# A change to a kernel

A Trainium2 kernel in raw Bass for eight cores. Each change is traced through the code before it is run; then its result is given, and at the end why.

## The inputs

From the reference program:

~~~python
kernel_name = 'mk_seq_preln_d1_jaxref_1024_a17713'
def setup_inputs(seed: int = 0):
    np.random.seed(seed)
    _w = jnp.asarray
    def _L0_attn_setup():
        import jax, jax.numpy as jnp
        import numpy as np
        import math
        N_HEADS = 16
        def _rope_tables(seq_len, head_dim):
            pos = jnp.arange(seq_len, dtype=jnp.float32)
            freqs = jnp.exp(jnp.arange(0, head_dim, 2, dtype=jnp.float32) * (-math.log(10000.0) / head_dim))
            angles = pos[:, None] * freqs[None, :]
            cos_emb = jnp.zeros((seq_len, head_dim), jnp.float32).at[:, 0::2].set(jnp.cos(angles))
            sin_emb = jnp.zeros((seq_len, head_dim), jnp.float32).at[:, 1::2].set(jnp.sin(angles))
            return (cos_emb, sin_emb)
        key = jax.random.key(seed)
        ks = jax.random.split(key, 5)
        B, S, D = (2, 2048, 1024)
        scale = 1.0 / math.sqrt(D)
        return {'x': jax.random.normal(ks[0], (B, S, D), jnp.float32), 'Wq': jax.random.normal(ks[1], (D, D), jnp.float32) * scale, 'Wk': jax.random.normal(ks[2], (D, D), jnp.float32) * scale, 'Wv': jax.random.normal(ks[3], (D, D), jnp.float32) * scale, 'Wo': jax.random.normal(ks[4], (D, D), jnp.float32) * scale}
    _L0_attn_in = _L0_attn_setup()
    def _L0_ffn_setup():
        import jax, jax.numpy as jnp
        import numpy as np
        EPS = 1e-05
        def rmsnorm(x):
            return x * jax.lax.rsqrt(jnp.mean(x * x, axis=-1, keepdims=True) + EPS)
        def act_quant(x):
            scale = 127.0 / jnp.clip(jnp.max(jnp.abs(x), axis=-1, keepdims=True), 1e-05)
            q = jnp.clip(jnp.round(x * scale), -128.0, 127.0) / scale
            return x + jax.lax.stop_gradient(q - x)
        def weight_quant(w):
            scale = 1.0 / jnp.clip(jnp.mean(jnp.abs(w)), 1e-05)
            q = jnp.clip(jnp.round(w * scale), -1.0, 1.0) / scale
            return w + jax.lax.stop_gradient(q - w)
        def bitlinear(x, w, b):
            xq = act_quant(rmsnorm(x))
            wq = weight_quant(w)
            return jnp.einsum('bsd,fd->bsf', xq, wq) + b
        key = jax.random.key(seed)
        k0, k1, k2 = jax.random.split(key, 3)
        B, S, D, F = (2, 8192, 1024, 4096)
        x = jax.random.normal(k0, (B, S, D), dtype=jnp.float32)
        w1 = jax.random.normal(k1, (F, D), dtype=jnp.float32) * (1.0 / np.sqrt(D))
        b1 = jnp.zeros((F,), dtype=jnp.float32)
        w2 = jax.random.normal(k2, (D, F), dtype=jnp.float32) * (1.0 / np.sqrt(F))
        b2 = jnp.zeros((D,), dtype=jnp.float32)
        return {'x': x, 'w1': w1, 'b1': b1, 'w2': w2, 'b2': b2}
    _L0_ffn_in = _L0_ffn_setup()
    _d = {
        "L0_attn_x": _L0_attn_in["x"],
        "L0_attn_Wq": _L0_attn_in["Wq"],
        "L0_attn_Wk": _L0_attn_in["Wk"],
        "L0_attn_Wv": _L0_attn_in["Wv"],
        "L0_attn_Wo": _L0_attn_in["Wo"],
        "L0_ffn_w1": _L0_ffn_in["w1"],
        "L0_ffn_b1": _L0_ffn_in["b1"],
        "L0_ffn_w2": _L0_ffn_in["w2"],
        "L0_ffn_b2": _L0_ffn_in["b2"],
    }
    _x0 = _d["L0_attn_x"]
    _d["L0_attn_x"] = jax.random.normal(jax.random.fold_in(jax.random.key(seed), 1), (4, 4096, 1024), dtype=_x0.dtype)
    del _x0
    return _d
~~~

## The kernel

This version passes the check below. Parts that the changes do not touch are left out, as marked.

~~~python
import math
from contextlib import ExitStack
import numpy as np
import concourse.bass as bass
import concourse.mybir as mybir
from concourse.bass_utils import run_bass_kernel_spmd
F32 = mybir.dt.float32
BF16 = mybir.dt.bfloat16
F16 = mybir.dt.float16
F8 = mybir.dt.float8e4
AF = mybir.ActivationFunctionType
ALU = mybir.AluOpType
AX = mybir.AxisListType.X
B, S, D, FF = 4, 4096, 1024, 4096
TQ = S // 2
NDC = D // 128
NP = 8
NTB = S // 512
NQB = TQ // 512
NKT = S // 128
NBLK = NQB * NP
NIT = NBLK * NKT
NTT = TQ // 128
EPS = 1e-5
RND = 1536.0
SCALE = 0.125
NE = 6
NKC = 9
# ... lines 29 to 40 stand in the diff
        self.slot_step = {}
# ... lines 42 to 47 stand in the diff
        self.rows_out(NTT - 1)
    def share(self, step):
        return RATE + {1: SHIFT, 2: -SHIFT}.get(step % (NKT // 2), 0.0)
    def new_slot(self, kind, t, i, n, cost):
        self.slot[(kind, t, i)] = len(self.slot)
        if self.step < NSTEP:
            for _ in range(n):
                if self.free > 0:
                    self.free -= 1
                    self.burst[self.step] += 1
                    continue
                while self.credit <= 0:
                    self.step += 1
                    self.credit += self.share(self.step)
                if self.step >= NSTEP:
                    return
                self.ops[self.step] += 1
                self.credit -= cost
            self.slot_step[(kind, t, i)] = self.step
# ... lines 67 to 72 stand in the diff
    def rows_out(self, t):
        for hf in range(2):
            self.new_slot("f2", t, hf, 32, 1.0)
    def rows_in(self, t, lo, hi):
        for fc in range(lo, hi):
            self.new_slot("f1", t, fc, 8, 1.0)
    def wo(self, t):
        for hf in range(2):
            self.new_slot("wo", t, hf, 8, 1.0)
    def one_block(self, fb):
        self.not_before((fb + 1) * STEPS + WO_STEP)
        t0 = 4 * fb
        self.wo(t0)
        self.ln[(fb, 0)] = self.step + 2
        if fb == NQB - 1:
            return self.last_block()
# ... lines 89 to 109 stand in the diff
                self.turn(t - 1)
            self.rows_in(t, 4, 8)
            if t + 1 < NTT:
                self.new_slot("t1", t + 1, 0, 8, TR_COST)
            self.rows_out(t - 1)
        self.turn(NTT - 1)
PLAN = Plan()
def build_nc():
    nc = bass.Bass("TRN2", target_bir_lowering=False)
    def din(name, shape):
        return nc.dram_tensor(name, shape, F32, kind="ExternalInput").ap()
# ... lines 121 to 124 left out
    woT = din("woT", [D, D])
    w1T = din("w1T", [D, FF])
    w2T = din("w2T", [FF, D])
    b1r = din("b1r", [1, FF])
    b2r = din("b2r", [1, D])
# ... lines 130 to 133 left out
    y_out = nc.dram_tensor("y", [TQ, D], F32, kind="ExternalOutput").ap()
    kscr = nc.dram_tensor("kscr", [16, 2, 32, S], BF16).ap()
    qscr = nc.dram_tensor("qscr", [16, 2, 32, TQ], BF16).ap()
    vscr = nc.dram_tensor("vscr", [NP, 128, NKT, 128], BF16).ap()
    woscr = nc.dram_tensor("woscr", [D, D], BF16).ap()
    st_all = ExitStack()
    with st_all:
        def mk(stack, name, shape, dtype=F32):
            return stack.enter_context(nc.sbuf_tensor(name, shape, dtype))
        SEMS = [
            "sBAR", "dEYF", "dEYB", "dEYE", "dWk", "dWq", "dWv0", "dWv1", "dCS0",
            "dCS1", "dCS2", "dWOS",
            "dXa0", "dXa1", "dXa2", "dXa3", "dXa4", "dXa5", "dXa6", "dXa7",
            "dA0", "dA1", "dA2", "dA3", "aW1", "vST", "aR", "vZ", "gZ", "pZT", "aZT", "pKQ", "vKR",
            "aKS", "pN", "vN", "pV", "aVE", "dKS0", "dKS1", "dKS2", "dKS3", "dKS4",
# ... lines 149 to 156 stand in the diff
        SM = {n: st_all.enter_context(nc.semaphore(n)) for n in SEMS}
        eye_f = mk(st_all, "eye_f", [128, 128])
        eye_b = mk(st_all, "eye_b", [128, 128], BF16)
        eye_h = mk(st_all, "eye_h", [128, 128], F16)
        ones_f = mk(st_all, "ones_f", [128, 128])
        ones_b = mk(st_all, "ones_b", [128, 32], BF16)
        negG = mk(st_all, "negG", [128, NP])
# ... lines 164 to 189 left out
        Vp = [mk(st_all, "Vp0", [128, NKT, 128], BF16)]
# ... lines 191 to 204 left out
        vst = [mk(st_A, f"vst{i}", [128, NP, 4, 128], BF16) for i in range(NVS)]
# ... lines 206 to 223 left out
        KQ = []
        for kind in ("k", "q"):
            for i in range(4):
                KQ.append((0, kind, i))
# ... lines 228 to 233 left out
        def v_unit(v):
            tb, r = divmod(v, 8)
# ... lines 236 to 238 left out
        def kv_pair(e, b, sem):
            qb, m = divmod(b, NP)
            e.dma_start(out=Kp[b % 2][:],
                        in_=kscr[2 * m:2 * m + 2].rearrange(
                            "h a f s -> (h a f) s")).then_inc(sem, 16)
            e.dma_start(out=Qp[b % 2][:],
                        in_=qscr[2 * m:2 * m + 2, :, :,
                                 qb * 512:(qb + 1) * 512].rearrange(
                            "h a f s -> (h a f) s")).then_inc(sem, 16)
        @block.sync
        def _(e):
            def load_rot(lo, hi, sem):
                e.dma_start(out=cos_s[:, lo:hi], in_=cosT[:, lo:hi]
                            ).then_inc(sem, 16)
                e.dma_start(out=sin_s[:, lo:hi], in_=sinT[:, lo:hi]
                            ).then_inc(sem, 16)
            def store_kq(n):
                tb, kind, i = KQ[n]
                scr = kscr if kind == "k" else qscr
# ... lines 258 to 264 left out
            def store_v(tb, m, sem):
                e.dma_start(out=vscr[m, :, 4 * tb:4 * tb + 4, :],
                            in_=vst[tb % NVS][:, m, :, :]).then_inc(sem, 16)
# ... lines 268 to 284 left out
            for tb in range(1, NTB):
# ... lines 286 to 288 left out
                for i in range(slots):
# ... lines 290 to 293 left out
                    for m in range(NP)[3 * i:3 * i + 3] if slots > 1 else range(NP):
# ... lines 295 to 300 left out
            e.dma_start(out=Vp[0][:, NKT - 4:NKT, :],
                        in_=vscr[0, :, NKT - 4:NKT, :]
                        ).then_inc(SM["dV7"], 16)
            e.wait_ge(SM["aVE"], 8 * NTB)
            for m in range(4, NP):
                store_v(NTB - 1, m, VSEM[1])
            e.wait_ge(VSEM[1], 16 * (NP * 2 + NP - 1))
        @block.gpsimd
        def _(e):
            def load_w(src, dst, sem):
                for hf in range(2):
                    e.dma_start(
                        out=dst[:, 4 * hf:4 * hf + 4, :],
                        in_=src[hf * 512:(hf + 1) * 512, :].rearrange(
                            "(c p) f -> p c f", p=128)).then_inc(sem, 16)
# ... lines 316 to 319 left out
            for hf in range(2):
                e.dma_start(
                    out=wv_b[:, :, hf * 512:(hf + 1) * 512],
                    in_=wvT[:, hf * 512:(hf + 1) * 512].rearrange(
                        "(c p) f -> p c f", p=128)
# ... lines 325 to 330 stand in the diff
                e.tensor_scalar(zb[t % 2][:], xs[t % 8][:],
                                mv[t % 4][:, 0:1], rs[t % 4][:, 0:1],
                                ALU.subtract, ALU.mult
# ... lines 334 to 337 left out
            for i in range(NVS):
                e.wait_ge(VSEM[i], 16 * NP * len(range(i, NTB - 1, NVS)))
            e.dma_start(out=Vp[0][:, 0:NKT - 4, :],
                        in_=vscr[0, :, 0:NKT - 4, :]).then_inc(SM["dP1"], 16)
        @block.vector
        def _(e):
# ... lines 344 to 348 left out
            e.memset(nrnd[:], -RND)
            e.drain().then_inc(SM["vG"], 1)
            def stats(t):
                if t >= NKT:
# ... lines 353 to 362 left out
            def rot(n):
                tb, kind, i = KQ[n]
# ... lines 365 to 367 left out
                elif n == 8:
                    e.wait_ge(SM["dCS1"], 32)
                elif tb == 4:
# ... lines 371 to 374 left out
                e.tensor_tensor(kcs[n % NKC][:, 0, :], bank(n % 2),
                                cos_s[:, sl], ALU.mult)
                e.tensor_tensor(kcs[n % NKC][:, 1, :], bank(n % 2),
                                sin_s[:, sl], ALU.mult
                                ).then_inc(SM["vKR"], 1)
            def normmax(n):
                tb, kind, i = KQ[n]
                dst = knm if kind == "k" else qnm
                e.wait_ge(SM["pN"], n + 1)
                e.reduce_max(dst[:, i, tb:tb + 1], bank(4 + n % 2), axis=AX
                             ).then_inc(SM["vN"], 1)
            def norm_rows0(t):
# ... lines 387 to 389 left out
                e.tensor_scalar(zb[t % 2][:], xs[t][:], mv[t][:, 0:1],
                                rs[t][:, 0:1], ALU.subtract, ALU.mult
# ... lines 392 to 404 left out
            for n in range(8, NKQ):
                tb, kind, i = KQ[n]
                normmax(n - 3)
                rot(n)
                if kind == "k":
# ... lines 410 to 413 left out
            e.reduce_max(kqm[:, 0:4], knm[:], axis=AX)
            e.reduce_max(kqm[:, 4:8], qnm[:], axis=AX)
            e.wait_ge(SM["aW1"], 32)
            e.reduce_sum(w1s1[:], w1sum[:], axis=AX)
            e.drain().then_inc(SM["vG"], 1)
            e.wait_ge(SM["pG"], 1)
            e.reduce_max(g44[:], PS[0:4, 0:256].rearrange(
                "p (a b) -> p a b", b=64), axis=AX)
# ... lines 422 to 437 left out
        def _(e):
# ... lines 439 to 465 left out
            def evac_v(v):
                tb, i, hf = v_unit(v)
                e.wait_ge(SM["pV"], v + 1)
                if v % 8 == 0 and tb >= NVS:
                    e.wait_ge(VSEM[tb % NVS], 16 * NP * (tb // NVS))
# ... lines 471 to 547 left out
        def _(e):
# ... lines 549 to 566 left out
            def proj_kq(n):
                tb, kind, i = KQ[n]
                w = wk_b if kind == "k" else wq_b
                if n in (0, 4):
                    e.wait_ge(SM["dWk" if kind == "k" else "dWq"], 32)
# ... lines 572 to 657 left out
        w2q = mk(st_all, "w2q", [128, 32, D], F8)
        Vp.append(mk(st_all, "Vp1", [128, NKT, 128], BF16))
        Et = [mk(st_all, f"Et{i}", [128, 1024], BF16) for i in range(NE)]
# ... lines 661 to 667 stand in the diff
        b1b = mk(st_all, "b1b", [128, FF])
        b2b = mk(st_all, "b2b", [128, D])
        Dn = mk(st_all, "Dn", [128, 512])
        Cn = mk(st_all, "Cn", [128, 512])
        Tn = mk(st_all, "Tn", [128, 512])
        wgt = mk(st_all, "wgt", [128, 1024], BF16)
        w2sum = mk(st_all, "w2sum", [128, 32])
# ... lines 675 to 679 left out
        s1c = mk(st_all, "s1c", [128, 4])
        k1c = mk(st_all, "k1c", [128, 4])
# ... lines 682 to 686 left out
        s2a = mk(st_all, "s2a", [128, 1])
        mx1 = mk(st_all, "mx1", [128, 1])
        rr = mk(st_all, "rr", [128, 1])
# ... lines 690 to 698 stand in the diff
        def cV(b):
            return bank(6 if b < NP and b % 2 else 4)
        def cD(b):
            return bank(7 if b < NP and b % 2 else 5)
        SLOT = PLAN.slot
        K0 = SLOT[("wo", NTT - 4, 0)]
        TAIL_BANKS = [6 + K0 % 2, 6 + (K0 + 1) % 2, 0, 1, 2, 3, 4, 5]
        TAIL = range(NTT - 4, NTT)
        DONE = {}
        n_act = 0
        for (kind, t, i), k in SLOT.items():
            if kind == "t2" and t in TAIL:
                n_act += 1
                DONE[k] = (SM["aX"], n_act)
# ... lines 713 to 734 stand in the diff
        @block.sync
        def _(e):
            def load_kvq(b):
                if b >= 2:
                    e.wait_ge(SM["pSC"], NKT * (b - 1))
                kv_pair(e, b, DK[b % 2])
                if b >= 2:
                    e.wait_ge(SM["pAV"], NKT * (b - 1))
                e.dma_start(out=Vp[b % 2][:], in_=vscr[b % NP]
# ... lines 744 to 750 stand in the diff
                e.dma_start(out=wo_v.rearrange("p (c f) -> p c f", f=1024)
# ... lines 752 to 812 stand in the diff
                    e.dma_start(out=y1[t % NY][:],
                                in_=x_tm[t * 128:(t + 1) * 128, :]
                                ).then_inc(YL[t % NY], 16)
            def store_y(t):
                e.wait_ge(SM["vOUT"], t + 1)
# ... lines 818 to 824 stand in the diff
                                ).then_inc(SM["gB2"], 1)
                if t >= 1:
                    store_y(t - 1)
# ... lines 828 to 830 left out
            for i in range(NY):
                e.wait_ge(YS[i], 16 * len(range(i, NTT, NY)))
        @block.tensor
        def _(e):
            def score(it):
                b, j = divmod(it, NKT)
# ... lines 837 to 839 left out
                elif j == 0:
# ... lines 841 to 850 left out
            def values(it):
                b, j = divmod(it, NKT)
                E = Et[it % NE]
                if it == 0:
                    e.wait_ge(SM["dP1"], 16)
                elif j == 0:
                    e.wait_ge(DV[b % 2], 16 * ((b + 1) // 2))
                if j == 0:
                    if b >= 2:
                        e.wait_ge(SM["vEV"], b - 1 if b <= NP else b)
                    if b == 4:
                        e.wait_ge(SM["vW2s"], 2)
                e.wait_ge(SM["aEX"], it + 1)
                if it == NKT - 4:
                    e.wait_ge(SM["dV7"], 16)
                for r in range(4):
                    e.matmul(cV(b)[32 * r:32 * r + 32, :],
                             Vp[b % 2][:, j, 32 * r:32 * r + 32],
                             E[:, 512 * (r // 2):512 * (r // 2) + 512],
                             start=(j == 0), stop=(j == NKT - 1),
                             tile_position=(0, 32 * r), skip_group_check=True)
            def sums(it):
                b, j = divmod(it, NKT)
                for r in range(4):
                    E = Et[(it + r % 2) % NE]
                    mm = e.matmul(cD(b)[32 * r:32 * r + 32, :], ones_b[:],
                                  E[:, 512 * (r // 2):512 * (r // 2) + 512],
                                  start=(j == 0), stop=(j == NKT - 2),
# ... lines 879 to 882 left out
            def wait_slot(k):
                if 2 <= k < K0 + 2:
                    e.wait_ge(*DONE[k - 2])
                if k >= K0 + 8:
                    e.wait_ge(*DONE[k - 8])
            def side():
                for fb in range(NQB):
                    e.wait_ge(SM["vCTX"], NP * (fb + 1))
                    e.wait_ge(SM["dWO"], 16 * (fb + 1))
                    for w in range(4):
                        t = 4 * fb + w
                        yield from heads(t)
                        if t == LATE:
# ... lines 896 to 906 stand in the diff
                        yield from turn2(t - 1)
                    yield from ffn1(t, 4, 8)
                    if t + 1 < NTT:
                        yield from turn1(t + 1)
                    for hf in range(2):
                        yield from ffn2(t - 1, hf)
                yield from turn2(NTT - 1)
                for hf in range(2):
                    yield from ffn2(NTT - 1, hf)
            def product(t, out, rows, w, start, stop):
                if t >= LATE:
# ... lines 918 to 926 left out
            def heads(t):
                w = t % 4
                for hf in range(2):
                    k = SLOT[("wo", t, hf)]
                    wait_slot(k)
                    for m in range(NP):
                        mm = product(
                            t, xbank(k), ctx[:, m, w * 128:(w + 1) * 128],
                            wo_v[:, m * 1024 + hf * 512:
                                 m * 1024 + hf * 512 + 512],
                            m == 0, m == NP - 1)
                        if m == NP - 1:
                            mm.then_inc(SM["pX"], 1)
                        yield
            def turn1(t):
                k = SLOT[("t1", t, 0)]
                e.wait_ge(SM["vQ1"], t + 1)
                wait_slot(k)
                for c in range(NDC):
                    mm = e.transpose(
                        xbank(k).bitcast(F16)[:, c * 128:(c + 1) * 128],
                        q1s[:, c * 128:(c + 1) * 128], eye_h[:])
                    if c == NDC - 1:
# ... lines 950 to 959 stand in the diff
                    for c in range(NDC):
                        mm = product(
                            t, xbank(k), q1f[:, c, :],
                            w1q[:, c, fc * 512:(fc + 1) * 512],
                            c == 0, c == NDC - 1)
                        if c == NDC - 1:
                            mm.then_inc(SM["pX"], 1)
                        yield
            def turn2(t):
                for q in range(4):
                    k = SLOT[("t2", t, q)]
                    e.wait_ge(SM["vQ2"], 4 * t + q + 1)
                    wait_slot(k)
# ... lines 973 to 989 stand in the diff
                    mm = product(
                        t, xbank(k), q2t(t)[:, fc, :],
                        w2q[:, fc, hf * 512:(hf + 1) * 512],
                        fc == 0, fc == 31)
                    if fc == 31:
                        mm.then_inc(SM["pX"], 1)
                    yield
            units = side()
            score(0)
            for p in range(NSTEP):
                s = p % (NKT // 2)
                if p < STEPS:
                    its = range(2 * p - 2, 2 * p) if p else range(0)
                elif s == 1:
# ... lines 1004 to 1006 left out
                if p > STEPS:
                    score(2 * p)
                if p != STEPS:
# ... lines 1010 to 1014 left out
                if p < STEPS:
                    score(2 * p + 2)
                if p == STEPS - 1:
                    score(2 * p + 3)
                for _ in range(PLAN.burst[p] + PLAN.ops[p]):
                    next(units)
                if p == 58:
                    e.wait_ge(SM["vW2s"], 1)
                    e.wait_ge(SM["vEV"], 3)
                    e.matmul(bank(4)[:, 0:1], ones_f[:], w2s1[:], start=True,
                             stop=True, skip_group_check=True
                             ).then_inc(SM["pW2s"], 1)
# ... lines 1027 to 1029 left out
            for _ in units:
                pass
        @block.scalar
        def _(e):
            def ln_chain(fb, part):
                w = slice(1, 4) if part else slice(0, 1)
                e.wait_ge(SM["vLN"], 2 * fb + part + 1)
# ... lines 1037 to 1041 left out
            def gelu(t):
                for hf in range(2):
                    e.wait_ge(*DONE[SLOT[("f1", t, 4 * hf + 3)]])
                    hh = hs(t, hf * 2048, 2048)
# ... lines 1046 to 1053 left out
            for it in range(NIT):
                p = it // 2
                m = (it // NKT) % NP
                if p >= STEPS and it % 2 == 0:
                    for (fb, part), step in PLAN.ln.items():
                        if p == step:
                            ln_chain(fb, part)
                    for t in range(NTT - 4):
                        if p == PLAN.gelu[t]:
                            gelu(t)
                        if p == PLAN.rms[t]:
# ... lines 1065 to 1068 left out
                e.activation(Et[it % NE][:], Sp[it % 2], AF.Exp,
# ... lines 1070 to 1073 left out
            for t in TAIL:
                gelu(t)
                for q in range(4):
                    e.drain()
                    e.activation(Et[q][:], hs(t, q * 1024, 1024),
# ... lines 1079 to 1081 left out
                for q in range(4):
                    k = SLOT[("t2", t, q)]
                    e.wait_ge(SM["pX"], k + 1)
                    if q == 0:
                        e.wait_ge(SM["pX"], SLOT[("f2", t - 2, 1)] + 1)
                    e.activation(q2t(t)[:, 8 * q:8 * q + 8, :],
                                 xbank(k).bitcast(F16).rearrange(
# ... lines 1089 to 1092 left out
        def _(e):
            def ctx_copy(b):
                e.wait_ge(SM["pAV"], NKT * (b + 1))
# ... lines 1096 to 1103 left out
                e.drain()
                e.tensor_tensor(Dn[:], Dn[:], Tn[:], ALU.add)
                e.drain()
            def ctx_recip(hf):
# ... lines 1108 to 1120 stand in the diff
                        e.drain()
                        e.reduce_sum(w2s1[:], w2sum[:], axis=AX
                                     ).then_inc(SM["vW2s"], 1)
                    return
                if g < 64:
                    c, q = divmod(g - 32, 4)
                    dst = w1q[:, c, q * 1024:(q + 1) * 1024]
                    th, nth = thr1, nthr1
                else:
# ... lines 1130 to 1139 stand in the diff
                e.wait_ge(SM["pW2s"], 1)
                e.tensor_scalar(a2m[:], bank(4)[:, 0:1], 1.0 / (D * FF), 1e-5,
                                ALU.mult, ALU.max)
                e.drain().then_inc(SM["vW2s"], 1)
                e.tensor_scalar(a2q[:], a2m[:], 1.0 / 127.0, None, ALU.mult)
                e.tensor_scalar(thr2[:], a2m[:], 0.5, None, ALU.mult)
                e.tensor_scalar(nthr2[:], a2m[:], -0.5, None, ALU.mult)
                e.drain()
            def ln_stats(t, w):
                yt = y1[t % NY]
# ... lines 1150 to 1152 left out
                e.reduce_max(mxn[:, w, 0:1], yt[:], axis=AX)
                e.tensor_reduce(mxn[:, w, 1:2], yt[:], AX, ALU.min)
                e.drain()
                e.bn_aggr(lnmv[:, w, :], bs2[:])
            def ln_scales(fb, part):
                w = slice(1, 4) if part else slice(0, 1)
                e.drain()
                e.tensor_tensor(tA[:, w], mxn[:, w, 0], lnmv[:, w, 0],
                                ALU.subtract)
                e.tensor_tensor(tB[:, w], lnmv[:, w, 0], mxn[:, w, 1],
                                ALU.subtract)
                e.drain()
                e.tensor_tensor(tA[:, w], tA[:, w], tB[:, w], ALU.max)
                e.wait_ge(SM["aLN"], 2 * fb + part + 1)
                e.drain()
                e.tensor_tensor(tA[:, w], tA[:, w], r2[:, w], ALU.mult)
# ... lines 1169 to 1172 left out
                e.tensor_scalar(c1o[:, w], tA[:, w], a1q[:, 0:1], None,
                                ALU.mult)
                e.drain()
                e.scalar_tensor_tensor(s1c[:, w], r2[:, w], 127.0, tB[:, w],
                                       ALU.mult, ALU.mult)
                e.drain()
                e.tensor_tensor(tA[:, w], lnmv[:, w, 0], s1c[:, w], ALU.mult)
                e.drain()
                e.tensor_scalar(k1c[:, w], tA[:, w], -1.0, RND, ALU.mult,
                                ALU.add)
                e.drain()
# ... lines 1184 to 1206 stand in the diff
                             apply_absolute_value=True)
            def h_sums(t):
                if t in TAIL:
                    e.wait_ge(SM["aSQ"], t - TAIL[0] + 1)
                e.drain()
                e.reduce_sum(s2a[:], ss4[:], axis=AX).then_inc(SM["vSS"], 1)
                e.reduce_max(mx1[:], hm[:], axis=AX)
            def h_scales(t):
                e.wait_ge(SM["aRR"], t + 1)
                e.drain()
                e.tensor_scalar(am2[:], mx1[:], rr[:, 0:1], 1e-5, ALU.mult,
                                ALU.max)
                e.drain()
                e.tensor_scalar(c2o[t % 2][:], am2[:], a2q[:, 0:1], None,
                                ALU.mult)
                e.reciprocal(am2[:], am2[:])
                e.drain()
                e.scalar_tensor_tensor(s2c[:], rr[:], 127.0, am2[:], ALU.mult,
                                       ALU.mult)
# ... lines 1226 to 1242 stand in the diff
                    yh = y1[t % NY][:, i * 512:(i + 1) * 512]
                    if i == 0:
                        e.wait_ge(YL[t % NY], 16 * (t // NY + 1))
                    e.wait_ge(SM["pX"], k + 1)
                    e.tensor_tensor(yh, xbank(k), yh, ALU.add
                                    ).then_inc(SM["vX"], 1)
                    if i == 1:
                        e.drain()
                        ln_stats(t, t % 4)
                        if t % 4 in (0, 3):
                            e.drain().then_inc(SM["vLN"], 1)
                elif kind == "t1":
# ... lines 1255 to 1260 stand in the diff
                    e.wait_ge(SM["pX"], k + 1)
                    e.scalar_tensor_tensor(
                        hs(t, i * 512, 512), xbank(k),
                        c1o[:, t % 4:t % 4 + 1],
                        b1b[:, i * 512:(i + 1) * 512], ALU.mult,
                        ALU.add).then_inc(SM["vX"], 1)
# ... lines 1267 to 1270 left out
            def norm_rows(fb, part):
                ln_scales(fb, part)
                if part == 0:
                    quant1(4 * fb)
# ... lines 1275 to 1278 left out
            def ffn2_out(t, hf):
                k = SLOT[("f2", t, hf)]
                yh = y1[t % NY][:, hf * 512:(hf + 1) * 512]
                if hf == 0:
                    e.wait_ge(SM["gB2"], t + 1)
                e.wait_ge(SM["pX"], k + 1)
                e.scalar_tensor_tensor(yh, xbank(k), c2o[t % 2][:, 0:1], yh,
                                       ALU.mult, ALU.add
                                       ).then_inc(SM["vX"], 1)
# ... lines 1288 to 1290 left out
            for p in range(NIT // 2):
                qb, ls = divmod(p, STEPS)
                s = p % (NKT // 2)
                if p >= NKT // 2:
                    b = p // (NKT // 2) - 1
                    if s == 1:
# ... lines 1297 to 1323 stand in the diff
                        quant_rows(t)
                    if p == PLAN.rms[t] + 2:
                        quant2(t, 2)
                        quant2(t, 3)
# ... lines 1328 to 1331 left out
            for u in SLOT:
                if u in PLAN.slot_step:
                    continue
                kind, t, i = u
                if kind == "f2" and i == 0 and t < NTT - 1:
                    h_stats(t + 1, 0)
                    h_stats(t + 1, 1)
                    h_sums(t + 1)
                    quant_rows(t + 1)
                    quant2(t + 1, 2)
                    quant2(t + 1, 3)
                if kind != "t2":
                    evac(*u)
                if kind == "wo" and i == 1 and t in (NTT - 4, NTT - 1):
                    norm_rows(NQB - 1, int(t == NTT - 1))
        barrier_all()
    return nc
def _rope_tables():
    pos = np.arange(S, dtype=np.float32)
# ... lines 1351 to 1357 left out
def kernel(L0_attn_x, L0_attn_Wq, L0_attn_Wk, L0_attn_Wv, L0_attn_Wo,
# ... lines 1359 to 1380 left out
    def own_first(a, qh, axis):
        lo, hi = np.split(a, 2, axis=axis)
        pair = (hi, lo) if qh else (lo, hi)
        return np.ascontiguousarray(np.concatenate(pair, axis=axis))
# ... lines 1385 to 1388 left out
    for c in range(8):
        b, qh = c // 2, c % 2
        in_maps.append({
            "x_tm": own_first(x[b], qh, 0),
            "wqE": wqE_h, "wkE": wkE_h, "wvT": wvT_h, "woT": woT_h,
            "w1T": w1T_h, "w2T": w2T_h, "b1r": b1r_h, "b2r": b2r_h,
# ... lines 1395 to 1403 left out
~~~

## The check

Each version is built for the chip and then run in the instruction-level simulator with its race detector on. The run must end, and the outputs must be finite and agree with the reference within bounds. A version can fail by a data race, a semaphore race, a deadlock, NaN or inf, wrong values, a read of memory that it has not written, or a refusal by the build. The simulator fills memory that was never written with NaN and refuses most reads of bytes that still belong to an earlier tile.

## Change 1, to the kernel above

~~~diff
--- before.py
+++ after.py
@@ -29,12 +29,15 @@
 NVS = 3
 NY = 5
 STEPS = NP * NKT // 2
-RATE = 5.0
+RATE = 4.25
 SHIFT = 3.6
-TR_COST = 0.4
+TR_COST = 0.26
 WO_STEP = 5
-BURST = 26
+BURST = 28
 NSTEP = NQB * STEPS
+NCH = 96
+NEARLY = 80
+LATE_STEP = STEPS + 14
 class Plan:
     def __init__(self):
         self.slot = {}
@@ -42,6 +45,7 @@
         self.ops = [0] * NSTEP
         self.burst = [0] * NSTEP
         self.ln, self.gelu, self.rms = {}, {}, {}
+        self.stat = {}
         self.step, self.credit, self.free = STEPS, 0.0, 0
         for fb in range(NQB):
             self.one_block(fb)
@@ -67,6 +71,8 @@
     def not_before(self, step):
         if self.step < step:
             self.step, self.credit = step, self.share(step)
+    def after_copy(self, step):
+        return step + 1 if step % (NKT // 2) == 0 else step
     def turn(self, t):
         for k in range(4):
             self.new_slot("t2", t, k, 8, TR_COST)
@@ -89,21 +95,32 @@
         for t in range(t0 + 1, t0 + 4):
             self.wo(t)
         self.ln[(fb, 1)] = self.step + 1
+        self.new_slot("t1", t0, 0, 8, TR_COST)
+        if t0:
+            self.turn(t0 - 1)
         for t in range(t0, t0 + 4):
-            self.rows_in(t, 0, 8)
+            self.rows_in(t, 0, 2)
+            if t > t0:
+                self.turn(t - 1)
+            self.rows_in(t, 2, 8)
+            if t < t0 + 3:
+                self.new_slot("t1", t + 1, 0, 8, TR_COST)
             g = self.step + 1
-            self.gelu[t], self.rms[t] = g, g + 6
+            s0 = self.after_copy(g + 1)
+            s1 = self.after_copy(s0 + 1)
+            self.gelu[t], self.stat[t], self.rms[t] = g, (s0, s1), s1 + 3
             self.not_before(g)
             if t:
                 self.free = BURST
                 self.rows_out(t - 1)
-            self.not_before(g + 10)
-        assert self.rms[t0 + 3] + 3 < (fb + 2) * STEPS, self.rms
+            self.not_before(self.rms[t] + 3)
+        assert self.rms[t0 + 3] + 4 < (fb + 2) * STEPS, self.rms
     def last_block(self):
         t0 = NTT - 4
         self.new_slot("t1", t0, 0, 8, TR_COST)
         for t in range(t0 + 1, NTT):
             self.wo(t)
+        self.turn(t0 - 1)
         for t in range(t0, NTT):
             self.rows_in(t, 0, 4)
             if t > t0:
@@ -149,8 +166,8 @@
             "dKS5", "dKS6", "dKS7", "dKS8", "dKS9",
             "dVS0", "dVS1", "dVS2", "dVS7", "dV7", "dP0", "dP1", "dHB", "vG", "pG", "aG",
             "dK0", "dK1", "dV0", "dV1", "pSC", "aEX", "pAV", "vEV", "vCTX",
-            "dB", "dWs0", "dWs1", "dWs2", "dWs3", "vWq", "vW2s", "pW2s",
-            "dWO", "dT1", "dT2a", "dT2b", "dXr0", "dXr1", "dXr2", "dXr3", "dXr4", "dXr5",
+            "dB1", "dB2", "dWs0", "dWs1", "dWs2", "dWs3", "dWx0", "dWx1", "vWq", "vW2s", "pW2s",
+            "dWO", "dXr0", "dXr1", "dXr2", "dXr3", "dXr4", "dXr5",
             "pX", "vX", "aX", "aSQ", "vLN", "aLN", "vQ1", "gB2", "aGE", "vSS", "aRR",
             "vQ2", "vOUT", "dY0", "dY1", "dY2", "dY3", "dY4", "dY5",
         ]
@@ -325,6 +342,8 @@
                 ).then_inc(SM["dWv0" if hf == 0 else "dWv1"], 16)
             e.dma_start(out=eye_h[:], in_=eyef).then_inc(SM["dEYE"], 16)
             for t in range(4, NKT):
+                if t == 16:
+                    e.dma_start(out=woscr, in_=woT).then_inc(SM["dWOS"], 16)
                 e.wait_ge(SM["aR"], t + 1)
                 if t >= 2:
                     e.wait_ge(SM["pZT"], t - 1)
@@ -661,7 +680,7 @@
         h = mk(st_all, "h", [128, FF])
         q1s = mk(st_all, "q1s", [128, D], F16)
         q1f = mk(st_all, "q1f", [128, NDC, 128], BF16)
-        q2s = [mk(st_all, f"q2s{i}", [128, 1024], F16) for i in range(2)]
+        q2s = [mk(st_all, f"q2s{i}", [128, 1024], F16) for i in range(4)]
         q2f = mk(st_all, "q2f", [128, 32, 128], BF16)
         y1 = [mk(st_all, f"y1_{i}", [128, D]) for i in range(NY)]
         ctx = mk(st_all, "ctx", [128, NP, 512], BF16)
@@ -690,9 +709,16 @@
         am2 = mk(st_all, "am2", [128, 1])
         s2c = mk(st_all, "s2c", [128, 1])
         c2o = [mk(st_all, f"c2o{i}", [128, 1]) for i in range(2)]
+        wx = [b2b, y1[NY - 1]]
         wst = [h[:, i * 1024:(i + 1) * 1024] for i in range(4)]
         wo_v = h.ap().bitcast(BF16)
         WSEM = [SM[f"dWs{i}"] for i in range(4)]
+        XWSEM = [SM[f"dWx{i}"] for i in range(2)]
+        def chunk_home(g):
+            if g < NEARLY:
+                return wst[g % 4], WSEM[g % 4], 16 * (g // 4 + 1)
+            i = g - NEARLY
+            return wx[i % 2][:], XWSEM[i % 2], 16 * (i // 2 + 1)
         YL = [SM[f"dXr{i}"] for i in range(NY)]
         YS = [SM[f"dY{i}"] for i in range(NY)]
         Sp = [PS[:, 0:1024], PS[:, 1024:2048]]
@@ -713,22 +739,14 @@
             else:
                 DONE[k] = (SM["vX"], k + 1 - n_act)
         hk = [Kp[i].ap().bitcast(F32) for i in range(2)]
-        qe = [Et[i].ap().bitcast(F16) for i in (4, 5)]
         def spare(t):
             return t in TAIL and t % 2 == 1
         def hs(t, lo, n):
             if spare(t):
                 return hk[lo // 2048][:, lo % 2048:lo % 2048 + n]
             return h[:, lo:lo + n]
-        def q2row(t, q):
-            if t in TAIL and q >= 2:
-                return qe[q - 2]
-            return q2s[q % 2][:]
         def q2t(t):
             return Vp[0] if spare(t) else q2f
-        q1b = q1s.ap().bitcast(BF16)
-        q2b = [x.ap().bitcast(BF16) for x in q2s]
-        DT2 = [SM["dT2a"], SM["dT2b"]]
         LATE = TAIL[0]
         def xbank(k):
             return bank(6 + k % 2 if k < K0 else TAIL_BANKS[(k - K0) % 8])
@@ -744,7 +762,7 @@
                             ).then_inc(DV[b % 2], 16)
             def load_wo(fb):
                 if fb == 0:
-                    e.wait_ge(SM["vWq"], 96)
+                    e.wait_ge(SM["vWq"], NEARLY)
                     e.wait_ge(SM["dWOS"], 16)
                 else:
                     e.wait_ge(SM["vQ2"], 4 * 4 * fb)
@@ -752,61 +770,40 @@
                             [:, 0:NDC, :],
                             in_=woscr.rearrange("(c p) f -> p c f", p=128)
                             ).then_inc(SM["dWO"], 16)
-            def flip1(t):
-                e.wait_ge(SM["vQ1"], t + 1)
-                if t:
-                    e.wait_ge(SM["pX"], SLOT[("f1", t - 1, 7)] + 1)
-                e.dma_start_transpose(q1f[:], q1b).then_inc(SM["dT1"], 16)
-            def flip2(t, q):
-                e.wait_ge(SM["vQ2"], 4 * t + q + 1)
-                if t and q == 0:
-                    e.wait_ge(SM["pX"], SLOT[("f2", t - 1, 1)] + 1)
-                e.dma_start_transpose(q2f[:, 8 * q:8 * q + 8, :], q2b[q % 2]
-                                      ).then_inc(DT2[q % 2], 16)
             load_kvq(1)
             for p in range(NSTEP):
                 b, s = divmod(p, NKT // 2)
                 if s == 0 and 1 <= b < NBLK - 1:
                     load_kvq(b + 1)
-                    if b == 1:
+                    if b == 5:
                         e.dma_start(out=b1b[:], in_=b1r.partition_broadcast(128)
-                                    ).then_inc(SM["dB"], 16)
-                        e.dma_start(out=b2b[:], in_=b2r.partition_broadcast(128)
-                                    ).then_inc(SM["dB"], 16)
+                                    ).then_inc(SM["dB1"], 16)
                 if p == STEPS - 1:
                     load_wo(0)
-                if p == PLAN.ln[(p // STEPS - 1, 0)] if p >= STEPS else False:
-                    flip1(4 * (p // STEPS - 1))
-                for t in range(LATE):
-                    if p == PLAN.gelu[t] and t % 4 < 3:
-                        flip1(t + 1)
-                    if p == PLAN.rms[t]:
-                        flip2(t, 0)
-                        flip2(t, 1)
+                for t in range(3, LATE, 4):
                     if p == PLAN.rms[t] + 2:
-                        flip2(t, 2)
-                        flip2(t, 3)
-                    if p == PLAN.rms[t] + 3 and t % 4 == 3:
                         load_wo(t // 4 + 1)
         @block.gpsimd
         def _(e):
-            for g in range(96):
+            def load_chunk(g):
+                dst, sem, _ = chunk_home(g)
+                if g < 32 or g >= 64:
+                    c = g % 32
+                    e.dma_start(out=dst, in_=w2T[c * 128:(c + 1) * 128, :]
+                                ).then_inc(sem, 16)
+                else:
+                    c, q = divmod(g - 32, 4)
+                    e.dma_start(out=dst,
+                                in_=w1T[c * 128:(c + 1) * 128,
+                                        q * 1024:(q + 1) * 1024]
+                                ).then_inc(sem, 16)
+            for g in range(NEARLY):
                 if g >= 4:
                     e.wait_ge(SM["vWq"], g - 3)
-                if g == 64:
-                    e.dma_start(out=woscr, in_=woT).then_inc(SM["dWOS"], 16)
-                if g < 32 or g >= 64:
-                    c = g % 32
-                    e.dma_start(out=wst[g % 4],
-                                in_=w2T[c * 128:(c + 1) * 128, :]
-                                ).then_inc(WSEM[g % 4], 16)
-                else:
-                    c, q = divmod(g - 32, 4)
-                    e.dma_start(out=wst[g % 4],
-                                in_=w1T[c * 128:(c + 1) * 128,
-                                        q * 1024:(q + 1) * 1024]
-                                ).then_inc(WSEM[g % 4], 16)
+                load_chunk(g)
             def load_x(fb):
+                if fb == 1:
+                    e.wait_ge(SM["vWq"], NCH)
                 for t in range(4 * fb, 4 * fb + 4):
                     if t >= NY:
                         e.wait_ge(YS[t % NY], 16 * (t // NY))
@@ -818,7 +815,14 @@
                 e.dma_start(out=y_out[t * 128:(t + 1) * 128, :],
                             in_=y1[t % NY][:]).then_inc(YS[t % NY], 16)
             load_x(0)
-            e.wait_ge(SM["dB"], 32)
+            for g in range(NEARLY, NCH):
+                if g >= NEARLY + 2:
+                    e.wait_ge(SM["vWq"], g - 1)
+                load_chunk(g)
+            e.wait_ge(SM["vWq"], NCH)
+            e.dma_start(out=b2b[:], in_=b2r.partition_broadcast(128)
+                        ).then_inc(SM["dB2"], 16)
+            e.wait_ge(SM["dB2"], 16)
             for t in range(NTT):
                 e.wait_ge(SM["vQ1"], t + 1)
                 e.tensor_tensor(y1[t % NY][:], y1[t % NY][:], b2b[:], ALU.add
@@ -896,11 +900,22 @@
                             yield from turn1(t)
                     if fb == NQB - 1:
                         break
+                    yield from turn1(4 * fb)
+                    if fb:
+                        yield from turn2(4 * fb - 1)
                     for t in range(4 * fb, 4 * fb + 4):
-                        yield from ffn1(t, 0, 8)
+                        yield from ffn1(t, 0, 2)
+                        if t % 4:
+                            yield from turn2(t - 1)
+                        yield from ffn1(t, 2, 8)
+                        if t % 4 < 3:
+                            yield from turn1(t + 1)
                         if t:
                             for hf in range(2):
                                 yield from ffn2(t - 1, hf)
+                        if t % 4 < 3:
+                            yield from turn2(t)
+                yield from turn2(LATE - 1)
                 for t in TAIL:
                     yield from ffn1(t, 0, 4)
                     if t > LATE:
@@ -950,10 +965,9 @@
                         mm.then_inc(SM["pX"], 1)
                     yield
             def ffn1(t, lo, hi):
-                if t >= LATE:
-                    e.wait_ge(*DONE[SLOT[("t1", t, 0)]])
-                else:
-                    e.wait_ge(SM["dT1"], 16 * (t + 1))
+                e.wait_ge(*DONE[SLOT[("t1", t, 0)]])
+                if t == 0:
+                    e.wait_ge(SM["vWq"], 64)
                 for fc in range(lo, hi):
                     k = SLOT[("f1", t, fc)]
                     wait_slot(k)
@@ -973,17 +987,15 @@
                     for c in range(8):
                         mm = e.transpose(
                             xbank(k).bitcast(F16)[:, c * 128:(c + 1) * 128],
-                            q2row(t, q)[:, c * 128:(c + 1) * 128], eye_h[:])
+                            q2s[q][:, c * 128:(c + 1) * 128], eye_h[:])
                         if c == 7:
                             mm.then_inc(SM["pX"], 1)
                         yield
             def ffn2(t, hf):
                 if hf == 0:
-                    if t >= LATE:
-                        e.wait_ge(*DONE[SLOT[("t2", t, 3)]])
-                    else:
-                        e.wait_ge(DT2[0], 32 * (t + 1))
-                        e.wait_ge(DT2[1], 32 * (t + 1))
+                    e.wait_ge(*DONE[SLOT[("t2", t, 3)]])
+                if t == 0 and hf == 0:
+                    e.wait_ge(SM["vWq"], NCH)
                 k = SLOT[("f2", t, hf)]
                 wait_slot(k)
                 for fc in range(32):
@@ -1108,13 +1120,17 @@
                 e.reciprocal(Dn[:, hf * 256:(hf + 1) * 256],
                              Dn[:, hf * 256:(hf + 1) * 256])
             def ctx_mult(b):
+                if b % NP == 0 and b:
+                    e.wait_ge(SM["pX"],
+                              SLOT[("wo", 4 * (b // NP) - 1, 1)] + 1)
                 e.drain()
                 e.tensor_tensor(ctx[:, b % NP, :], Cn[:], Dn[:], ALU.mult
                                 ).then_inc(SM["vCTX"], 1)
             def w_chunk(g):
-                e.wait_ge(WSEM[g % 4], 16 * (g // 4 + 1))
+                src, sem, landed = chunk_home(g)
+                e.wait_ge(sem, landed)
                 if g < 32:
-                    e.reduce_sum(w2sum[:, g:g + 1], wst[g % 4], axis=AX,
+                    e.reduce_sum(w2sum[:, g:g + 1], src, axis=AX,
                                  apply_absolute_value=True
                                  ).then_inc(SM["vWq"], 1)
                     if g == 31:
@@ -1130,10 +1146,9 @@
                     dst = w2q[:, g - 64, :]
                     th, nth = thr2, nthr2
                 e.drain()
-                e.tensor_scalar(wgt[:], wst[g % 4], nth[:, 0:1], None,
-                                ALU.is_lt)
-                e.drain()
-                e.scalar_tensor_tensor(dst, wst[g % 4], th[:, 0:1], wgt[:],
+                e.tensor_scalar(wgt[:], src, nth[:, 0:1], None, ALU.is_lt)
+                e.drain()
+                e.scalar_tensor_tensor(dst, src, th[:, 0:1], wgt[:],
                                        ALU.is_gt, ALU.subtract,
                                        saturate=False).then_inc(SM["vWq"], 1)
             def w2_scale():
@@ -1184,23 +1199,16 @@
             def quant1(t):
                 w = t % 4
                 e.drain()
-                if t:
-                    e.wait_ge(SM["dT1"], 16 * min(t, LATE))
-                q = e.tensor_scalar(q1s[:], y1[t % NY][:], s1c[:, w:w + 1],
-                                    k1c[:, w:w + 1], ALU.mult, ALU.add)
-                if t < LATE:
-                    e.drain()
-                    q = e.tensor_scalar(q1b, q1s[:], RND, None, ALU.subtract)
-                q.then_inc(SM["vQ1"], 1)
+                e.tensor_scalar(q1s[:], y1[t % NY][:], s1c[:, w:w + 1],
+                                k1c[:, w:w + 1], ALU.mult, ALU.add
+                                ).then_inc(SM["vQ1"], 1)
             def h_stats(t, hf):
                 e.wait_ge(SM["aGE"], 2 * t + hf + 1)
                 e.drain()
                 for q in range(2) if t not in TAIL else ():
                     hq = h[:, hf * 2048 + q * 1024:hf * 2048 + (q + 1) * 1024]
-                    if t and hf == 0:
-                        e.wait_ge(DT2[q], 32 * t)
-                    e.scalar_tensor_tensor(q2s[q][:], hq, 1.0, hq, ALU.mult,
-                                           ALU.mult,
+                    e.scalar_tensor_tensor(q2s[2 * hf + q][:], hq, 1.0, hq,
+                                           ALU.mult, ALU.mult,
                                            accum_out=ss4[:, 2 * hf + q:
                                                          2 * hf + q + 1])
                 e.reduce_max(hm[:, hf:hf + 1], hs(t, hf * 2048, 2048), axis=AX,
@@ -1226,17 +1234,11 @@
                 e.drain()
             def quant2(t, q):
                 e.drain()
-                if t > LATE and q == 0:
+                if t and q == 0:
                     e.wait_ge(SM["pX"], SLOT[("t2", t - 1, 3)] + 1)
-                if t <= LATE and q < (4 if t < LATE else 2) and t + q // 2:
-                    e.wait_ge(DT2[q % 2], 32 * t + 16 * (q // 2))
-                r = e.tensor_scalar(q2row(t, q), hs(t, q * 1024, 1024),
-                                    s2c[:, 0:1], RND, ALU.mult, ALU.add)
-                if t < LATE:
-                    e.drain()
-                    r = e.tensor_scalar(q2b[q % 2], q2row(t, q), RND, None,
-                                        ALU.subtract)
-                r.then_inc(SM["vQ2"], 1)
+                e.tensor_scalar(q2s[q][:], hs(t, q * 1024, 1024), s2c[:, 0:1],
+                                RND, ALU.mult, ALU.add
+                                ).then_inc(SM["vQ2"], 1)
             def evac(kind, t, i):
                 k = SLOT[(kind, t, i)]
                 if kind == "wo":
@@ -1255,6 +1257,13 @@
                     e.wait_ge(SM["pX"], k + 1)
                     e.tensor_scalar(
                         q1f[:], xbank(k).bitcast(F16).rearrange(
+                            "p (c q) -> p c q", q=128), RND, None,
+                        ALU.subtract).then_inc(SM["vX"], 1)
+                elif kind == "t2":
+                    e.wait_ge(SM["pX"], k + 1)
+                    e.tensor_scalar(
+                        q2f[:, 8 * i:8 * i + 8, :],
+                        xbank(k).bitcast(F16).rearrange(
                             "p (c q) -> p c q", q=128), RND, None,
                         ALU.subtract).then_inc(SM["vX"], 1)
                 elif kind == "f1":
@@ -1297,27 +1306,30 @@
                         ctx_copy(b)
                     if s in (2, 3):
                         ctx_recip(s - 2)
-                    if s == 4:
+                    if s == (7 if b % NP == 0 and b else 4):
                         ctx_mult(b)
                 if qb == 0:
-                    while g < 96 and 4 * g < 3 * (ls + 1):
+                    while g < NEARLY and 8 * g < 5 * (ls + 1):
                         w_chunk(g)
                         g += 1
                     if ls == 60:
                         w2_scale()
                     continue
                 if p == STEPS:
-                    e.wait_ge(SM["dB"], 32)
+                    e.wait_ge(SM["dB1"], 16)
                 for u, step in PLAN.slot_step.items():
                     if step == p:
                         evac(*u)
                 for (fb, part), step in PLAN.ln.items():
                     if p == step:
                         norm_rows(fb, part)
+                while g < NCH and 5 * (g - NEARLY) <= 2 * (p - LATE_STEP):
+                    w_chunk(g)
+                    g += 1
                 for t in range(NTT - 4):
-                    if p == PLAN.gelu[t] + 1:
+                    if p == PLAN.stat[t][0]:
                         h_stats(t, 0)
-                    if p == PLAN.gelu[t] + 2:
+                    if p == PLAN.stat[t][1]:
                         h_stats(t, 1)
                         h_sums(t)
                     if p == PLAN.rms[t]:
~~~

### Trace

1. The diff, in order.
- Constants: RATE 4.25, TR_COST 0.26, BURST 28; new NCH=96, NEARLY=80, LATE_STEP=STEPS+14.
- Plan: `t1`/`t2` slots in every block, `stat`, an assert with `+ 4`, and `self.turn(t0 - 1)` in `last_block`.
- Semaphores: dB split into dB1/dB2; dWx0/dWx1 added; dT1, dT2a, dT2b removed.
- Phase A gpsimd: the woscr cast DMA moves there.
- Buffers: q2s grows from 2 to 4; `wx` = b2b and y1[4]; `chunk_home`; q2row, q1b, q2b and qe go.
- Sync: flip1/flip2 go; load_wo(0) waits vWq 80; b1b is loaded at b==5.
- gpsimd: 80 chunks, load_x(0), 16 chunks through wx, then b2b.
- Tensor: turn1/turn2 for all rows; ffn1/ffn2 wait on DONE and vWq.
- Vector: ctx_mult waits pX and moves to s=7 for some b; w_chunk uses chunk_home; quant1, h_stats and quant2 lose the DMA waits; evac gains a `t2` arm; new chunk and stat steps.

2. Does the plan's assert hold? STEPS=128, steps relative to the block's 128-multiple. Block fb=1 begins at 5. Work to g is 64+2.08+8.32+64+2.08=140.48; the last op has prior cost 140.22, and 33 steps give 140.25, so it lands on step 37 and g=38, stat (39,40), rms 43. f2 leaves 36 charged ops, ending at 46. The next tile needs 74.4, ending at 63: g=64, rms 69, f2 to 72. Then g=90, rms 95, f2 to 97, not_before 98. The last tile ends at 115: g=116, rms 121. 121+4=125 < 128. Block 0 has less work. The assert holds.

3. Are the early chunks done before h is taken for wo? `8 * g < 5 * (ls + 1)`: g=0 at ls 0, g=31 at ls 49, g=64 at ls 102, g=79 at ls 126. w2_scale at ls 60 falls between g=31 and g=64, as thr2 needs. load_wo(0) waits vWq 80, so all wst reads are over.

4. Late chunks: g=80 goes to b2b with dWx0 16, g=81 to y1[4] with dWx1 16, g=82 waits vWq 81 (chunks 0 to 80 consumed), g=95 waits 94. Each home has its own semaphore and one DMA in flight. load_x(0) fills y1[0..3] only; load_x(1) waits vWq 96 before y1[4]; b2b's real load waits 96 too. Vector issues g=95 when 75 <= 2*(p-142), at p=180. ffn2(0) comes near step 191 and waits vWq 96. No cycle: the evacs before p=180 need only tensor work already issued.

5. The woscr copy casts F32 to BF16; the Trainium skill's DMA page ties casting to GpSimd issue, and this is gpsimd. Its reader waits dWOS 16. b1b: dB1 16 is waited at p==STEPS, before any f1 evac.

6. h_stats writes q2s[2*hf+q] with no wait. Could turn2(t-1) still be reading it? `turn(t-1)` precedes gelu[t] in the plan, and vector's own evac of t2(t-1,3) waits `pX` k+1 at an earlier step. That wait orders the write. quant2 repeats it explicitly for q==0. ctx_mult for b=8 runs at p=151 and waits the last wo product of tile 3 before overwriting ctx[0]; vector's evac needed that count as well.

7. Steady t1/t2 slots have slot_step entries, so `for u, step in PLAN.slot_step.items()` calls evac, whose new arm writes q2f and increments vX. q2f's previous readers, f2(t-2), were evacuated earlier in slot order. The callers of quant1 for later rows are partly in lines left out; nothing is concluded there.

8. Now the last block. `not_before((fb + 1) * STEPS + WO_STEP)` with fb=3 gives 517, while NSTEP = 4*128 = 512. In new_slot, `if self.step < NSTEP` is false, so no last-block slot enters slot_step. With K0 = wo(12,0): wo(12) is K0..K0+1, t1(12) K0+2, wo(13..15) K0+3..K0+8, the new t2(11,0..3) K0+9..K0+12, f1(12,0..7) K0+13..K0+20, t1(13) K0+21, f2(11) K0+22..23. Tensor follows this order through `yield from turn2(LATE - 1)`.

9. Who evacuates t2(11)? It is outside slot_step, so the step loop does not. The tail loop, which the diff does not touch, has `if kind != "t2": evac(*u)`, so it skips all four. Scalar's tail handles only `for t in TAIL`, 12 to 15. No printed line reads these four banks into q2f.

10. Yet DONE: `if kind == "t2" and t in TAIL` is false for t=11, so those slots are counted as vX increments: DONE[K0+12] = (vX, K0+13). From here vX runs 4 behind what DONE expects.

11. Follow the tail. After wo(15,1) vX = K0+9. Tensor issues t2(11), its waits being DONE[K0+1..K0+4], met. f1(12,0..3) wait up to vX K0+9, met; vector evacuates them, vX = K0+13. f1(12,4..7) wait K0+10..K0+13, met; vector evacuates, vX = K0+17. t1(13) waits DONE[K0+13] = K0+14, met; evac gives K0+18. ffn2(11) waits K0+13, met by the wrong increments, and multiplies the q2f of tile 10.

12. Next in the vector tail is f2(11,0): it first runs h_stats(12,0), which waits aGE 25, and h_stats(12,1), which waits aGE 26. Scalar's gelu(12) waits `DONE[SLOT[("f1", t, 4 * hf + 3)]]`: for hf=0, f1(12,3), vX K0+17, met. For hf=1, f1(12,7), vX K0+21. vX stands at K0+18, and its only producer, vector, is stopped at aGE 26, which gelu(12) hf=1 must raise. Each waits for the other.

13. Could a race come earlier? The shortfall makes vX waits stricter, never earlier, and banks of K0+9..12 have no reader. The stale q2f values cannot be judged because the run does not end. The forecast is a hang between scalar and vector in the tail, certain on every schedule, ahead of wrong values in tile 11.

Verdict before the run: it deadlocks (chance of passing: 4 in 100).

### Result

The version deadlocked.

~~~text
DeadlockException: Deadlock detected!
simulate(): machine quiescent with 5 timeline(s) still parked — deadlock:
  Core 0: PE waits for DVE, DVE waits for PE.
  Core 0: PE is stuck at I-7604 (EventSemaphore, just before kernel.py:988): vX (Sem187) is 18 and must be >= 19. DVE I-26770 (TensorScalarPtr, kernel.py:1271) would add 1, but comes 1 instruction after I-26769, where DVE is stuck; 233 more instructions would add to it.
  Core 0: DVE is stuck at I-26769 (EventSemaphore, just before kernel.py:1271): pX (Sem186) is 18 and must be >= 19. PE I-7632 (Matmult, kernel.py:988) would add 1, but comes 28 instructions after I-7604, where PE is stuck; 289 more instructions would add to it.
  Core 0: SP is stuck at I-3155 (EventSemaphore, just before kernel.py:258): pSC (Sem163) is 348 and must be >= 352. PE I-7612 (Matmult, kernel.py:851) would add 1, but comes 8 instructions after I-7604, where PE is stuck; 675 more instructions would add to it.
  Core 0: ACT is stuck at I-23835 (EventSemaphore, just before kernel.py:1081): pSC (Sem163) is 348 and must be >= 349. PE I-7612 (Matmult, kernel.py:851) would add 1, but comes 8 instructions after I-7604, where PE is stuck; 675 more instructions would add to it.
  Core 0: PL is stuck at I-3451 (EventSemaphore, just before kernel.py:792): vWq (Sem176) is 93 and must be >= 94. DVE I-26775 (TensorScalarPtr, kernel.py:1151) would add 1, but comes 6 instructions after I-26769, where DVE is stuck; 2 more instructions would add to it.
~~~

## Trying a fix

On core 0 PE, in `turn2`, wants `vX` 19 and has 18; DVE, at an `f1` evacuation, wants `pX` 19 and has 18. Slots 0 to 17 are `wo` 0 to 7, `t1(0)`, `f1(0)` and `t1(1)`. Slots 18 and 19 are `f1(1,0)` and `f1(1,1)`; `t2(0)` has 20 to 23. The added `if t % 4 < 3` with `yield from turn2(t)` issues `t2(0)` before slot 18. `wait_slot(20)` needs DONE[18], `vX` 19, while DVE needs slot 18's product. The next tile's `turn2(t - 1)` already stands in plan order, so the extra call must go. The same walk must also evacuate `t2(11)`: it lies outside `slot_step`, and the tail loop skips every `t2`, although DONE counts it in `vX` (steps 9 to 12).

~~~diff
--- before.py
+++ after.py
@@ -914,6 +914,4 @@
                             for hf in range(2):
                                 yield from ffn2(t - 1, hf)
-                        if t % 4 < 3:
-                            yield from turn2(t)
                 yield from turn2(LATE - 1)
                 for t in TAIL:
@@ -1353,5 +1351,5 @@
                     quant2(t + 1, 2)
                     quant2(t + 1, 3)
-                if kind != "t2":
+                if kind != "t2" or t not in TAIL:
                     evac(*u)
                 if kind == "wo" and i == 1 and t in (NTT - 4, NTT - 1):
~~~

PE now issues each slot once, in plan order, so its yields match `ops` and `burst`. Vector evacuates `t2(11)` between `wo(15)` and `f1(12)`, giving `vX` the four counts DONE expects; scalar keeps the `t2` slots of TAIL. The write to `q2f` follows the readers of tile 10 through `pX`. The remaining risk is a later race or a `quant1` call in left-out lines that does not suit the new `t1` slots. Chance of passing: 83 in 100.

The patched version passed the check.

The run confirms that the block 0 hang is gone and that nothing else fails in the simulator; the patched version was not run on a chip. The patch cures the fault: a duplicate issue is removed, and the only waits added on vector are the `pX` waits that belong to the missing evacuations of `t2(11)`. It gives up no part of the change and no overlap that Plan foresaw. The tail hunk was not tested alone, so the run does not prove the hang of steps 11 and 12. No other printed place needs mending.

## Why change 1 failed

`wait_slot(k)`, with `DONE[k - 2]` for `2 <= k < K0 + 2`, and `evac`, with `pX` at `k + 1`, hold only if PE issues each slot once, in Plan order. A slot that DONE counts in `vX` also needs a vector evacuation. Before the change DMA flips filled `q2f` for tiles below LATE, which had no t2 slots. The Trainium skill's hang page names unsatisfiable waits as a hang cause, so a chip would hang too (not run).

The trace in hindsight. It reached the outcome by a wrong cause. Steps 9 to 12 found t2(11) left unevacuated, a real second fault that the patched version no longer has; the hang they derive was never reached.

Step 4 is false: "the evacs before p=180 need only tensor work already issued". Slot 18 falls at p=174, and its matmul follows the blocked turn2(0); vWq 93 fits, since g=92 runs at p=172 and g=93 at 175. Step 13 is false: "a hang between scalar and vector in the tail"; it is PE and DVE in block 0.

Step 8 compared tensor order with Plan only for the last block. Step 7 left quant1's later callers open; the passing run shows no fault there.

To carry over. When a schedule adds slots to a plan, list each block's slot numbers and the tensor generator's yields side by side, and check that every slot is issued once, in that order, and evacuated once on each path, tail included.
